# A change to a kernel

A Trainium2 kernel in Tile. Each change is traced through the code before it is run; then its result is given, and at the end why.

## The inputs

From the reference program:

~~~python
kernel_name = 'mk_hybrid_d1_jaxref_r4_895a68'
~~~

The reference program's inputs, by name, type and shape:

~~~text
L0_attn_a_x: float32 [2, 2048, 256]
L0_attn_a_wq: float32 [256, 256]
L0_attn_a_wk: float32 [256, 256]
L0_attn_a_wv: float32 [256, 256]
L0_attn_a_wo: float32 [256, 256]
L0_attn_b_Wqk: float32 [256, 512]
L0_attn_b_bqk: float32 [512]
L0_attn_b_Wgate: float32 [256, 16]
L0_attn_b_bgate: float32 [16]
L0_attn_b_Wproj: float32 [256, 256]
L0_attn_b_bproj: float32 [256]
L0_ffn_gate_w: float32 [8, 256]
L0_ffn_w1: float32 [8, 256, 256]
L0_ffn_w2: float32 [8, 256, 256]
~~~

## The kernel

This version passes the check below. Parts that the changes do not touch are left out, as marked.

~~~python
from contextlib import ExitStack
import concourse.bass as bass
import concourse.tile as tile
from concourse import mybir
from concourse._compat import with_exitstack
F32 = mybir.dt.float32
I32 = mybir.dt.int32
BF16 = mybir.dt.bfloat16
AF = mybir.ActivationFunctionType
ALU = mybir.AluOpType
AX = mybir.AxisListType
PSUM = bass.MemoryType.PSUM
DRAM = bass.MemoryType.DRAM
P = 128
B, S, D = 2, 2048, 256
N = B * S
NT = N // P
GT = 4
NG = NT // GT
GW = GT * P
BG = NG // B
NC = D // P
H, HD = 16, 16
HW = HD + 1
EPS_LN = 1e-5
EPS_ATTN = 1e-6
# ... lines 27 to 31 left out
PAD = 256
# ... lines 33 to 41 left out
TOK = D4 + D + H
ORDERED = {mybir.EngineType.PE, mybir.EngineType.Activation, mybir.EngineType.DVE, mybir.EngineType.Pool}
STEPS = [2.0 * 4.0**-i for i in range(13)] + [2.0**-24]
def _constants():
# ... lines 46 to 48 left out
    parts, first, two = {}, {}, {}
# ... lines 50 to 81 left out
    at, all_parts, cols = {}, [], 0
# ... lines 83 to 88 left out
        at[place] = (begin, cols - begin)
    return np.ascontiguousarray(np.concatenate(all_parts, 1)), at
@with_exitstack
def hybrid_kernel(ctx: ExitStack, tc: tile.TileContext, x, wq, wk, wv, wo, wqk, bqk, wgate, bgate, wproj, bproj,
                  gate_wt, w1t, w2t, consts, out, at):
    nc = tc.nc
    cpool = ctx.enter_context(tc.tile_pool(name="const", bufs=1))
# ... lines 96 to 102 left out
    def part(t, name):
        o, n = at[name]
        return t[:, o : o + n]
# ... lines 106 to 109 left out
    cst = constants(cpool, "parts", F32, nc.scalar)
    two = constants(cpool, "two", BF16, nc.gpsimd)
    def con(name):
        return part(cst, name)
    ident = con("ident")
# ... lines 115 to 117 left out
    xg = []
# ... lines 119 to 141 left out
        for to, n in ((0, C4), (C4, P - C4)):
# ... lines 143 to 147 left out
    nc.sync.dma_start(out=bt_sb[:, 0 : D4 + D], in_=bqk[C4 : 2 * D].partition_broadcast(P))
    nc.sync.dma_start(out=bt_sb[:, D4 + D : TOK], in_=bgate.partition_broadcast(P))
    bproj_sb = cpool.tile([P, D], F32, name="bproj_sb")
    nc.sync.dma_start(out=bproj_sb, in_=bproj.partition_broadcast(P))
    class Norm:
        def __init__(self, pool, xin):
            self.xin = xin
            self.stats = pool.tile([P, GT, 6], F32, name="ln_stats", tag="ln_stats")
            self.mv = pool.tile([P, GT, 2], F32, name="ln_mv", tag="ln_mv")
            self.rstd = pool.tile([P, GT], F32, name="ln_rstd", tag="ln_rstd")
        def measure(self, i):
            nc.vector.bn_stats(self.stats[:, i, :], self.xin[:, i, :])
            nc.vector.bn_aggr(self.mv[:, i, :], self.stats[:, i, :])
        def scale(self):
            nc.vector.tensor_scalar_add(self.rstd, self.mv[:, :, 1], EPS_LN)
            nc.gpsimd.tensor_tensor(self.rstd, self.rstd, con("neg_half"), ALU.pow)
        def apply(self, xn, i):
            nc.vector.tensor_scalar(xn[:, i, 0:D], self.xin[:, i, :], self.mv[:, i, 0:1], self.rstd[:, i : i + 1],
                                    ALU.subtract, ALU.mult)
    def layernorm(pool, xin, xn):
        norm = Norm(pool, xin)
        for i in range(GT):
            norm.measure(i)
        norm.scale()
        for i in range(GT):
            norm.apply(xn, i)
    def transposed(pool, psum, xn, copies=None):
        xnT = pool.tile([P, NC, GW], F32, name="xnT", tag="xnT")
        for c in range(NC):
            pt = psum.tile([P, GW], F32, name="xnT_ps", tag="mm")
            for i in range(GT):
                nc.tensor.transpose(pt[:, i * P : (i + 1) * P], xn[:, i, c * P : (c + 1) * P], ident)
            if c and copies is None:
                nc.vector.tensor_copy(xnT[:, c, :], pt)
# ... lines 182 to 200 stand in the diff
            fst = constants(one, "first", F32, nc.scalar)
            wk_sb, wq_sb, wv_sb, wo_sb = (weight(w, f"{n}_sb", D, nc.scalar, one)
                                          for w, n in ((wk, "wk"), (wq, "wq"), (wv, "wv"), (wo, "wo")))
            pool = st.enter_context(tc.tile_pool(name="la", bufs=2))
            spool = st.enter_context(tc.tile_pool(name="la_st", bufs=2))
            mm = st.enter_context(tc.tile_pool(name="la_mm", bufs=2, space=PSUM))
            sc = st.enter_context(tc.tile_pool(name="la_sc", bufs=1, space=PSUM))
            po = st.enter_context(tc.tile_pool(name="la_o", bufs=1, space=PSUM))
            pkv = st.enter_context(tc.tile_pool(name="la_kv", bufs=1, space=PSUM))
            nil = zeros[:, 0:1].to_broadcast([P, GW])
            vms = []
            for n in range(3):
# ... lines 213 to 362 stand in the diff
        for k in range(N, NROW, P):
            nc.sync.dma_start(out=rows[k : k + P, :], in_=zeros)
            nc.sync.dma_start(out=acc[k : k + P, :], in_=zeros[:, 0:D])
        acc_t = acc[0:N, :].rearrange("(g n p) d -> g p n d", p=P, n=GT)
        rows_t = rows[0:N, :].rearrange("(g n p) d -> g p n d", p=P, n=GT)
        pool = st.enter_context(tc.tile_pool(name=f"mr_{name}", bufs=1))
        score = pool.tile([P, 2, NT // 2, E], F32, name="score")
        class Route:
            def __init__(self, g, psum):
                self.g, self.psum = g, psum
                self.norm = Norm(pool, xg[g])
            def store(self):
                nc.sync.dma_start(out=acc_t[self.g], in_=xg[self.g])
            def normalize(self):
                self.xr = pool.tile([P, GT, XR], F32, name="xr", tag="xr")
                for i in range(GT):
                    self.norm.apply(self.xr, i)
            def transposes(self, copies=None):
                self.xnT = transposed(pool, self.psum, self.xr, copies)
            def logits(self):
                lt_ps = self.psum.tile([P, P], F32, name="lt_ps", tag="mm")
                for c in range(NC):
                    for i in range(GT):
                        nc.tensor.matmul(lt_ps[32 * i : 32 * i + 32, :], gate_sb[:, c, :],
                                         self.xnT[:, c, i * P : (i + 1) * P], start=(c == 0), stop=(c == NC - 1))
                self.lt = pool.tile([P, P], F32, name="lt", tag="lt")
                nc.scalar.copy(self.lt, lt_ps)
            def probabilities(self):
                l_ps = self.psum.tile([P, GT, 32], F32, name="l_ps", tag="mm")
                nc.tensor.transpose(l_ps.rearrange("p i r -> p (i r)"), self.lt, ident)
                l_ps = l_ps[:, :, 0:E]
                mx = pool.tile([P, GT], F32, name="r_max", tag="r_max")
                nc.vector.reduce_max(mx, l_ps, axis=AX.X)
                ex = pool.tile([P, GT, E], F32, name="r_exp", tag="r_exp")
                nc.vector.tensor_tensor(ex, l_ps, mx.unsqueeze(2).to_broadcast([P, GT, E]), ALU.subtract)
                nc.scalar.activation(ex, ex, AF.Exp)
                self.ex = ex
            def normalized(self):
                ex = self.ex
                sums = pool.tile([P, GT], F32, name="r_sum", tag="r_sum")
                nc.vector.reduce_sum(sums, ex, axis=AX.X)
                nc.vector.reciprocal(sums, sums)
                self.pr = pool.tile([P, GT, E], F32, name="probs", tag="probs")
                nc.vector.tensor_tensor(self.pr, ex, sums.unsqueeze(2).to_broadcast([P, GT, E]), ALU.mult)
                nc.gpsimd.tensor_copy(self.xr[:, :, D:XR], self.pr)
                nc.sync.dma_start(out=rows_t[self.g], in_=self.xr)
            def pairs(self):
                mine = self.pr.unsqueeze(3).to_broadcast([P, GT, E, E])
                theirs = self.pr.unsqueeze(2).to_broadcast([P, GT, E, E])
                bef = pool.tile([P, GT, 2, E, E], F32, name="bef", tag="bef")
                tie = pool.tile([P, GT, E, E], F32, name="tie", tag="tie")
                nc.vector.tensor_tensor(bef[:, :, 0], theirs, mine, ALU.is_gt)
                nc.vector.tensor_tensor(tie, theirs, mine, ALU.is_equal)
                nc.gpsimd.tensor_tensor(tie.rearrange("p i a b -> p i (a b)"), tie.rearrange("p i a b -> p i (a b)"),
                                        con("earlier").unsqueeze(1).to_broadcast([P, GT, E * E]), ALU.mult)
                nc.gpsimd.tensor_tensor(bef[:, :, 0], bef[:, :, 0], tie, ALU.add)
                nc.gpsimd.tensor_tensor(bef[:, :, 1], bef[:, :, 0], theirs, ALU.mult)
                self.bef = bef
            def ranks(self):
                both = pool.tile([P, GT, 2, E], F32, name="both", tag="both")
                nc.vector.reduce_sum(both, self.bef, axis=AX.X)
                rank, front = both[:, :, 0, :], both[:, :, 1, :]
                nc.vector.tensor_scalar(front, front, THRESHOLD, -16.0, ALU.is_ge, ALU.mult)
                nc.vector.scalar_tensor_tensor(rank, rank, 1.0, self.pr, ALU.add, ALU.subtract)
                g = self.g
# ... lines 428 to 450 stand in the diff
        with ExitStack() as st:
            pool = st.enter_context(tc.tile_pool(name=f"mx_{name}", bufs=2))
            one = st.enter_context(tc.tile_pool(name=f"mo_{name}", bufs=1))
            mm = st.enter_context(tc.tile_pool(name=f"mm_{name}", bufs=4, space=PSUM))
            yp = st.enter_context(tc.tile_pool(name=f"my_{name}", bufs=2, space=PSUM))
            sm = st.enter_context(tc.tile_pool(name=f"ms_{name}", bufs=2, space=PSUM))
            r_ps = sm.tile([P, 2, P], F32, name="r_ps", tag="sm")
            for h in range(2):
                nc.tensor.transpose(r_ps[:, h, :], score[:, h].rearrange("p t e -> p (t e)"), ident)
            R = one.tile([P, 2 * P], F32, name="R")
            nc.vector.tensor_copy(R, r_ps.rearrange("p h t -> p (h t)"))
            thr = one.tile([P, 1], F32, name="thr")
            nc.vector.memset(thr, -8.0)
            hit = one.tile([P, 2 * P], BF16, name="hit")
            steps = con("thirds").rearrange("p (i k) -> p i k", k=3)
            def total(cols, lhs, n=1):
                t_ps = sm.tile([P, n], F32, name="t_ps", tag="sm")
                nc.tensor.matmul(t_ps, lhs, cols, start=True, stop=True)
                return t_ps
            for i, d in enumerate(STEPS):
                cand = pool.tile([P, 3], F32, name="cand", tag="cand")
                nc.vector.tensor_scalar(cand, steps[:, i, :], thr, None, ALU.add)
                n_in = pool.tile([P, 3], BF16, name="n_in", tag="n_in")
                for k in range(3):
                    nc.vector.tensor_scalar(hit, R, cand[:, k : k + 1], None, ALU.is_ge, ALU.add,
# ... lines 476 to 479 left out
                nc.vector.tensor_scalar(got, cnt, float(CAP), None, ALU.is_ge, ALU.add, accum_out=up)
                nc.vector.scalar_tensor_tensor(thr, up, d, thr, ALU.mult, ALU.add)
            n_gt = one.tile([P, 1], BF16, name="n_gt")
            keep = one.tile([P, 2 * P], F32, name="keep")
            nc.vector.tensor_scalar(keep, R, thr, None, ALU.is_gt, ALU.add, accum_out=n_gt)
            eq = one.tile([P, 2 * P], F32, name="eq")
            nc.vector.tensor_scalar(eq, R, thr, None, ALU.is_equal)
            nil = zeros[:, 0:1].to_broadcast([P, 2 * P])
            run = one.tile([P, 2 * P], F32, name="run")
            last = one.tile([P, 2], BF16, name="last")
# ... lines 490 to 505 left out
            s_ps = sm.tile([P, 2, P], F32, name="s_ps", tag="sm")
            for h in range(2):
                nc.tensor.transpose(s_ps[:, h, :], run[:, h * P : (h + 1) * P], ident)
            slot = one.tile([P, 2 * P], I32, name="slot")
# ... lines 510 to 517 left out
            w_ps = [mm.tile([P, 2, 4, 16], F32, name=f"w_ps{q}", tag="mm") for q in range(2)]
# ... lines 519 to 564 left out
            for e in range(E):
# ... lines 566 to 577 left out
                for b in range(GT):
                    y_ps = yp.tile([P, D], F32, name="y_ps", tag="y")
# ... lines 580 to 584 left out
                    add = nc.gpsimd.indirect_dma_start(
# ... lines 586 to 589 left out
                    for other in added:
                        tc.add_manual_dep(add.ins, other.ins.name, landed, reason="sums of the expert before")
# ... lines 592 to 594 left out
    def windowed_attention(src, added, route):
        src_t = src[0:N, :].rearrange("(g n p) d -> g p n d", p=P, n=GT)
        with ExitStack() as st:
            one = st.enter_context(tc.tile_pool(name="wa_one", bufs=1))
            pool = st.enter_context(tc.tile_pool(name="wa", bufs=2))
            kpool = st.enter_context(tc.tile_pool(name="wa_k", bufs=2))
            mm = st.enter_context(tc.tile_pool(name="wa_mm", bufs=2, space=PSUM))
            sc = st.enter_context(tc.tile_pool(name="wa_sc", bufs=1, space=PSUM))
            pp = st.enter_context(tc.tile_pool(name="wa_pt", bufs=2, space=PSUM))
            vms = []
            for n in range(3):
                vm = one.tile([P, GT, 2, H4 // 2, 2, HD], F32, name=f"wvm{n}")
# ... lines 607 to 615 left out
            class Group:
                def __init__(self, g):
                    self.g, self.first = g, g % BG == 0
                    self.past = groups.get(g - 1)
                def begin(self):
                    self.norm = Norm(pool, xg[self.g])
                def normalize(self):
                    self.xn = pool.tile([P, GT, D], F32, name="wa_xn", tag="xn", bufs=1)
                    for i in range(GT):
                        self.norm.apply(self.xn, i)
                    nc.gpsimd.tensor_tensor(xg[self.g], xg[self.g], bproj_sb.unsqueeze(1).to_broadcast([P, GT, D]),
                                            ALU.add)
                def transposes(self):
                    self.xnT = transposed(pool, mm, self.xn, "ACT")
                    self.tk = kpool.tile([P, GT, TOK], F32, name="tk", tag="tk")
                    self.own = self.tk[:, :, D4 + C4 : D4 + D]
# ... lines 632 to 677 left out
                def gates_begin(self):
                    self.gl = gl = pool.tile([P, GT, H], F32, name="gl", tag="gl")
                    gm = pool.tile([P, GT], F32, name="gm", tag="gm")
                    logits = self.tk[:, :, D4 + D : TOK]
# ... lines 682 to 732 left out
            class Tile:
                def __init__(self, g, i):
                    self.g, self.i, self.t = g, i, (g % BG) * GT + i
                def scores(self):
                    i, t = self.i, self.t
                    kT, qm = groups[self.g].kT, groups[self.g].qm
                    tok = slice(i * P, (i + 1) * P)
# ... lines 740 to 747 left out
                    for n in range(2):
                        nc.tensor.matmul(sn[:, n].rearrange("p h c -> p (h c)"), ident_bf,
                                         mask_sb[:, on + n * 256 : on + n * 256 + 256], start=True, stop=False,
                                         skip_group_check=True)
                    nc.tensor.matmul(sb, ident_bf, mask_sb[:, ob : ob + 256], start=True, stop=False,
                                     skip_group_check=True)
# ... lines 754 to 766 left out
                    nc.tensor.matmul(sb, qm[96:P, 1, tok], kT[96:P, k0 - P : k0 + P], start=False, stop=True,
                                     skip_group_check=True)
                def maxima(self):
# ... lines 770 to 775 left out
                    self.den = pool.tile([P, H4], F32, name="wden", tag="wden")
# ... lines 777 to 784 left out
                def transpose(self, k):
                    o, w = ((0, 3), (3, 4), (7, 2))[k]
                    skip = max(0, 2 - self.t) if k == 0 else max(0, 1 - self.t) if k == 1 else 0
                    ps = pp.tile([P, w, P], F32, name="pt_ps", tag="pt")
                    for n in range(skip, w):
                        nc.tensor.transpose(ps[:, n, :], self.pr[:, (o + n) * P : (o + n + 1) * P], ident)
                    pt = pool.tile([P, w, P], F32, name="pt", tag=f"pt{k}")
                    nc.scalar.copy(pt[:, skip:w, :], ps[:, skip:w, :])
                    if k == 0:
                        self.pts = []
                    self.pts.append(pt)
# ... lines 796 to 803 left out
                def others(self):
                    og = groups[self.g].og
                    self.o_ps = pp.tile([P, 3, P], F32, name="wo_ps", tag="pt")
                    nc.tensor.transpose(self.o_ps[:, 1, :], og[:, self.i, 0:P], ident)
                    nc.tensor.transpose(self.o_ps[:, 2, :], self.cb, ident)
                    self.cT = pool.tile([P, 2, P], F32, name="cT", tag="cT")
                    nc.scalar.copy(self.cT, self.o_ps[:, 1:3, :])
                def values(self):
                    g, i, t, o_ps, pts = self.g, self.i, self.t, self.o_ps, self.pts
                    vb = groups[g].vb
                    def va(back):
                        n = g * GT + i - back
                        return vms[n // GT % 3][:, n % GT]
                    nc.tensor.transpose(o_ps[0:R4, 0, :], groups[g].og[:, i, P:D4], ident)
                    def weigh(pair, par, v, p, q, start):
                        nc.tensor.matmul(o_ps[R4 + 32 * pair : R4 + 32 * pair + 32, 0, q],
                                         v[:, par, pair].rearrange("p s e -> p (s e)"), p, start=start, stop=True,
                                         skip_group_check=True)
                    everyone = slice(0, P)
                    far = [(0, 2 - n, pts[0][:, n, :]) for n in range(3) if t >= 2 - n]
                    far += [(1, 1 - n, pts[1][:, n, :]) for n in range(2) if t >= 1 - n]
                    near = [(par, half) for par in range(2) for half in range(2)]
                    for k in range(5):
                        if k < len(far):
                            par, back, p = far[k]
                            weigh(0, par, va(back), p, everyone, k == 0)
                        if k < 4:
                            par, half = near[k]
                            q = slice(64 * half, 64 * half + 64)
                            for pair, pt in ((1, pts[1][:, 2 + par, q]), (2, pts[2][:, par, q])):
                                weigh(pair, par, va(0) if half else vb[:, i], pt, q, k == 0)
                    nc.vector.tensor_tensor(self.cT[:, 1, :], o_ps[:, 0, :], self.cT[:, 1, :], ALU.mult)
                def project(self):
                    y_ps = mm.tile([P, D], F32, name="pj_ps", tag="mm")
                    for c in range(NC):
                        nc.tensor.matmul(y_ps, self.cT[:, c, :], wproj_sb[:, c, :], start=(c == 0), stop=(c == NC - 1))
# ... lines 840 to 852 stand in the diff
                    last.transpose(0)
                    last.transpose(1)
                    last.coefficients()
                    call(groups, last.g, "sum_values", last.i)
                if i == 0:
                    call(groups, g, "softmax_begin")
                if now:
                    now.scores()
                if last:
                    last.transpose(2)
                if now:
                    now.maxima()
                    now.exponentials((2, 3))
                if i == 0:
                    call(groups, coming, "keys_before")
                    call(groups, g, "softmax_end")
                    if coming + 1 < NG:
                        groups[behind] = Group(behind)
                elif i == 1:
                    call(routes, past, "normalize")
                    call(routes, past - 1, "pairs")
                elif i == 2:
                    call(groups, coming, "gates_begin")
                    measure(groups, behind, 2, 3)
                    if behind in groups:
                        groups[behind].norm.scale()
                    call(routes, past - 1, "ranks")
                else:
                    call(groups, behind, "normalize")
                    call(groups, coming, "sum_scores", 0)
                    call(groups, coming, "sum_scores", 1)
                for n in ((0, 1), (2,), (3,), ())[i]:
                    call(groups, g, "weigh_values", n)
# ... lines 886 to 924 left out
            for g in range(NG):
                load = nc.sync.dma_start(out=xg[g], in_=src_t[g])
                for add in added:
                    tc.add_manual_dep(load.ins, add.ins.name, landed, reason="sums of the last expert")
            with tc.manual_schedule(engines=ORDERED):
# ... lines 930 to 949 left out
                last = None
                for g in range(NG):
                    for i in range(GT):
                        now = Tile(g, i)
                        slot(g, i, now, last)
                        last = now
# ... lines 956 to 961 left out
    with ExitStack() as st:
        route, rows, score = router(st, mid, "a")
        linear_attention(route)
        added = experts(mid, "a", rows, score)
    with ExitStack() as st:
        route, rows, score = router(st, out, "b")
        windowed_attention(mid, added, route)
        experts(out, "b", rows, score)
def kernel(**inputs):
# ... lines 971 to 976 left out
    consts, at = _constants()
# ... lines 978 to 985 left out
    arrays, args = {}, []
    for name, v in given.items():
        v = np.ascontiguousarray(v)
        arrays[f"in_{name}"] = v
        args.append(nc.dram_tensor(f"in_{name}", v.shape, mybir.dt.from_np(v.dtype), kind="ExternalInput").ap())
# ... lines 991 to 995 left out
~~~

## The check

Each version is built for the chip and then run in the instruction-level simulator with its race detector on. The run must end, and the outputs must be finite and agree with the reference within bounds. A version can fail by a data race, a semaphore race, a deadlock, NaN or inf, wrong values, a read of memory that it has not written, or a refusal by the build. The simulator fills memory that was never written with NaN and refuses most reads of bytes that still belong to an earlier tile. Tile gives a tile its slot at its first write; tiles of one tag take their slots in the order in which the code first writes them, while other ready work may be reordered; a deadlock over slots is found when the kernel is built.

## Change 1, to the kernel above

~~~diff
--- before.py
+++ after.py
@@ -182,19 +182,13 @@
             else:
                 nc.scalar.copy(xnT[:, c, :], pt)
         return xnT
-    class Queue:
-        def __init__(self):
-            self.items = []
-        def step(self):
-            while self.items:
-                try:
-                    next(self.items[0])
-                    return
-                except StopIteration:
-                    self.items.pop(0)
-        def flush(self):
-            while self.items:
-                self.step()
+    def call(of, g, name, *args):
+        if g in of:
+            getattr(of[g], name)(*args)
+    def measure(of, g, *tiles):
+        if g in of:
+            for i in tiles:
+                of[g].norm.measure(i)
     def linear_attention(route):
         with ExitStack() as st:
             one = st.enter_context(tc.tile_pool(name="la_one", bufs=1))
@@ -213,150 +207,239 @@
                 vm = one.tile([P, 544], F32, name=f"vm{n}")
                 nc.gpsimd.memset(vm, 0.0)
                 vms.append(vm)
-            def feature(dst, ps):
-                r = pool.tile([P, GW], F32, name="f_relu", tag="f_relu")
-                e = pool.tile([P, GW], F32, name="f_exp", tag="f_exp")
-                nc.scalar.activation(r, ps, AF.Relu)
-                nc.scalar.activation(e, ps, AF.Exp)
-                nc.vector.scalar_tensor_tensor(dst, e, 1.0, r, ALU.min, ALU.add)
-            def project(xnT, w, hf):
-                ps = mm.tile([P, GW], F32, name="qk_ps", tag="mm")
-                for c in range(NC):
-                    nc.tensor.matmul(ps, w[:, c, hf * P : (hf + 1) * P], xnT[:, c, :],
-                                     start=(c == 0), stop=(c == NC - 1))
-                return ps
-            zs = {}
-            def prepare(g):
-                xn = pool.tile([P, GT, D], F32, name="la_xn", tag="xn", bufs=1)
-                layernorm(pool, xg[g], xn)
-                xnT = transposed(pool, mm, xn)
-                yield
-                kT = pool.tile([P, 2, GW], F32, name="kT", tag="kT")
-                z = pool.tile([P, 2, GW], F32, name="z", tag="z", bufs=1)
-                zl = pool.tile([P, 2], F32, name="z_last", tag="z_last")
-                zs[g] = zl
-                for hf in range(2):
-                    feature(kT[:, hf, :], project(xnT, wk_sb, hf))
-                    init = 0.0 if g % BG == 0 else zs[g - 1][:, hf : hf + 1]
-                    nc.vector.tensor_tensor_scan(z[:, hf, :], kT[:, hf, :], nil, init, ALU.add, ALU.add)
-                nc.gpsimd.tensor_copy(zl, z[:, :, GW - 1])
-                yield
-                qT = pool.tile([P, 2, GW], F32, name="qT", tag="qT", bufs=1)
-                for hf in range(2):
-                    feature(qT[:, hf, :], project(xnT, wq_sb, hf))
-                    nc.gpsimd.tensor_tensor(z[:, hf, :], qT[:, hf, :], z[:, hf, :], ALU.mult)
-                yield
-                d_ps = mm.tile([P, P], F32, name="den_ps", tag="mm")
-                hr = part(fst, "head_rows").rearrange("p (h r) -> p h r", h=2)
-                for hf in range(2):
+            groups, routes = {}, {}
+            class Group:
+                def __init__(self, g):
+                    self.g = g
+                    self.norm = Norm(pool, xg[g])
+                def normalize(self):
+                    self.xn = pool.tile([P, GT, D], F32, name="la_xn", tag="xn", bufs=1)
                     for i in range(GT):
-                        nc.tensor.matmul(d_ps[32 * i : 32 * i + 32, :], hr[:, hf, :], z[:, hf, i * P : (i + 1) * P],
-                                         start=(hf == 0), stop=(hf == 1))
-                den = pool.tile([P, P], F32, name="den", tag="den")
-                nc.vector.tensor_scalar_add(den, d_ps, EPS_ATTN)
-                nc.vector.reciprocal(den, den)
-                yield
-                rh = part(fst, "row_heads").rearrange("p (i h c) -> p i h c", i=GT, h=2)
-                qd = pool.tile([P, 2, GW], F32, name="qd", tag="qd")
-                for hf in range(2):
-                    r_ps = mm.tile([P, GW], F32, name="rden_ps", tag="mm")
+                        self.norm.apply(self.xn, i)
+                def transposes(self):
+                    self.xnT = transposed(pool, mm, self.xn)
+                def project(self, w, hf):
+                    ps = mm.tile([P, GW], F32, name="qk_ps", tag="mm")
+                    for c in range(NC):
+                        nc.tensor.matmul(ps, w[:, c, hf * P : (hf + 1) * P], self.xnT[:, c, :],
+                                         start=(c == 0), stop=(c == NC - 1))
+                    r = pool.tile([P, GW], F32, name="f_relu", tag="f_relu")
+                    e = pool.tile([P, GW], F32, name="f_exp", tag="f_exp")
+                    nc.scalar.activation(r, ps, AF.Relu)
+                    nc.scalar.activation(e, ps, AF.Exp)
+                    return r, e
+                def feature(self, dst):
+                    r, e = self.begun
+                    nc.vector.scalar_tensor_tensor(dst, e, 1.0, r, ALU.min, ALU.add)
+                def keys(self, hf):
+                    if hf == 0:
+                        self.kT = pool.tile([P, 2, GW], F32, name="kT", tag="kT")
+                        self.z = pool.tile([P, 2, GW], F32, name="z", tag="z", bufs=1)
+                        self.zl = pool.tile([P, 2], F32, name="z_last", tag="z_last")
+                    self.begun = self.project(wk_sb, hf)
+                def key_sums(self, hf):
+                    self.feature(self.kT[:, hf, :])
+                    init = 0.0 if self.g % BG == 0 else groups[self.g - 1].zl[:, hf : hf + 1]
+                    nc.vector.tensor_tensor_scan(self.z[:, hf, :], self.kT[:, hf, :], nil, init, ALU.add, ALU.add)
+                    if hf == 1:
+                        nc.gpsimd.tensor_copy(self.zl, self.z[:, :, GW - 1])
+                def queries(self, hf):
+                    if hf == 0:
+                        self.qT = pool.tile([P, 2, GW], F32, name="qT", tag="qT", bufs=1)
+                    self.begun = self.project(wq_sb, hf)
+                def products(self, hf):
+                    self.feature(self.qT[:, hf, :])
+                    nc.gpsimd.tensor_tensor(self.z[:, hf, :], self.qT[:, hf, :], self.z[:, hf, :], ALU.mult)
+                def normalizers(self):
+                    d_ps = mm.tile([P, P], F32, name="den_ps", tag="mm")
+                    hr = part(fst, "head_rows").rearrange("p (h r) -> p h r", h=2)
+                    for hf in range(2):
+                        for i in range(GT):
+                            nc.tensor.matmul(d_ps[32 * i : 32 * i + 32, :], hr[:, hf, :],
+                                             self.z[:, hf, i * P : (i + 1) * P], start=(hf == 0), stop=(hf == 1))
+                    self.den = pool.tile([P, P], F32, name="den", tag="den")
+                    nc.vector.tensor_scalar_add(self.den, d_ps, EPS_ATTN)
+                    nc.vector.reciprocal(self.den, self.den)
+                def divide(self):
+                    rh = part(fst, "row_heads").rearrange("p (i h c) -> p i h c", i=GT, h=2)
+                    self.qd = qd = pool.tile([P, 2, GW], F32, name="qd", tag="qd")
+                    r_ps = [mm.tile([P, GW], F32, name="rden_ps", tag="mm") for _ in range(2)]
+                    for k in range(GT):
+                        for hf in range(2):
+                            i = (k + hf) % GT
+                            rows = slice(32 * i, 32 * i + 32)
+                            nc.tensor.matmul(r_ps[hf][:, i * P : (i + 1) * P], rh[rows, i, hf, :], self.den[rows, :],
+                                             start=True, stop=True)
+                    for hf in range(2):
+                        nc.vector.tensor_tensor(qd[:, hf, :], r_ps[hf], self.qT[:, hf, :], ALU.mult)
+                    self.qm = qm = pool.tile([P, 2, 2, GW], F32, name="qm", tag="qm")
+                    for par in range(2):
+                        o = at["parity"][0] + par
+                        nc.scalar.activation(qm[:, par, :, :], qd, AF.Copy, scale=cst[:, o : o + 1])
+            carried = {"state": None, "sums": None}
+            class Tile:
+                def __init__(self, g, i):
+                    self.g, self.i = g, i
+                    self.tok = slice(i * P, (i + 1) * P)
+                def scores(self):
+                    own, tok = groups[self.g], self.tok
+                    s_ps = [sc.tile([P, 4, P], F32, name=f"s_ps{j}", tag=f"sc{j}") for j in range(4)]
+                    for hf in range(2):
+                        for j in range(4):
+                            rows = slice(32 * j, 32 * j + 32)
+                            nc.tensor.matmul(s_ps[j][:, 2 * hf : 2 * hf + 2, :], own.kT[rows, hf, tok],
+                                             own.qm[rows, :, hf, tok], start=True, stop=True)
+                    causal = part(fst, "causal").unsqueeze(1).to_broadcast([P, 4, P])
+                    self.at_sb = []
+                    for j in range(4):
+                        a = pool.tile([P, 4, P], F32, name="a_sb", tag=f"a{j}")
+                        if j == 3:
+                            raw = pool.tile([P, 4, P], F32, name="a_raw", tag="a_raw")
+                            nc.scalar.copy(raw, s_ps[j])
+                            nc.gpsimd.tensor_tensor(a, raw, causal, ALU.mult)
+                        else:
+                            nc.vector.tensor_tensor(a, s_ps[j], causal, ALU.mult)
+                        self.at_sb.append(a)
+                def values(self):
+                    own, tok = groups[self.g], self.tok
+                    v_ps = mm.tile([P, D], F32, name="v_ps", tag="mm")
+                    for c in range(NC):
+                        nc.tensor.matmul(v_ps, own.xnT[:, c, tok], wv_sb[:, c, :], start=(c == 0), stop=(c == NC - 1))
+                    self.vm = vm = vms[(self.g * GT + self.i) % 3]
+                    for par in range(2):
+                        to = vm[:, par * D : par * D + D].rearrange("p (q s e) -> p q s e", s=2, e=HD)
+                        nc.scalar.copy(to[:, :, par, :],
+                                       v_ps.rearrange("p (q s e) -> p q s e", s=2, e=HD)[:, :, par, :])
+                    k_ps = mm.tile([P, NC, P], F32, name="kt_ps", tag="mm")
+                    for hf in range(2):
+                        nc.tensor.transpose(k_ps[:, hf, :], own.kT[:, hf, tok], ident)
+                    self.kt = pool.tile([P, NC, P], F32, name="k_tok", tag="k_tok")
+                    nc.scalar.copy(self.kt, k_ps)
+                def outputs(self):
+                    g, i, vm = self.g, self.i, self.vm
+                    qd = groups[g].qd
+                    first = g % BG == 0 and i == 0
+                    last = g % BG == BG - 1 and i == GT - 1
+                    oT_ps = po.tile([P, 2, P], F32, name="oT_ps", tag="oT")
+                    if not first:
+                        for hf in range(2):
+                            nc.tensor.matmul(oT_ps[:, hf, :], carried["state"][:, hf, :], qd[:, hf, self.tok],
+                                             start=(hf == 0), stop=False, skip_group_check=True)
+                    for hf in range(2):
+                        for par in range(2):
+                            for j in range(4):
+                                o = par * D + (4 * hf + j) * 32
+                                nc.tensor.matmul(oT_ps[32 * j : 32 * j + 32, hf, :], vm[:, o : o + 32],
+                                                 self.at_sb[j][:, 2 * hf + par, :],
+                                                 start=(first and hf == 0 and par == 0), stop=(hf == 1 and par == 1),
+                                                 skip_group_check=True)
+                    self.oT = pool.tile([P, NC, P], F32, name="oT", tag="oT")
+                    nc.scalar.copy(self.oT, oT_ps)
+                    if not last:
+                        if first:
+                            carried["sums"] = pkv.tile([P, 2, P], F32, name="st_ps", tag="kv")
+                        st_ps = carried["sums"]
+                        pairs = vm.rearrange("p (a b) -> p a b", a=2)[:, :, 0:D].rearrange(
+                            "p a (q s e) -> p q a s e", s=2, e=HD)[:, :, :, 0, :]
+                        for hf in range(2):
+                            nc.tensor.matmul(st_ps[:, hf, :].rearrange("p (q a e) -> p q a e", a=2, e=HD),
+                                             self.kt[:, hf, :], pairs[:, 4 * hf : 4 * hf + 4, :, :],
+                                             start=(first and hf == 0), stop=True, skip_group_check=True)
+                        carried["state"] = state = spool.tile([P, 2, P], F32, name="state", tag="state")
+                        nc.vector.tensor_tensor(state, st_ps,
+                                                part(fst, "heads").unsqueeze(1).to_broadcast([P, 2, P]), ALU.mult)
+                def project(self):
+                    y_ps = mm.tile([P, D], F32, name="wo_ps", tag="mm")
+                    for c in range(NC):
+                        nc.tensor.matmul(y_ps, self.oT[:, c, :], wo_sb[:, c, :], start=(c == 0), stop=(c == NC - 1))
+                    x = xg[self.g][:, self.i, :]
+                    nc.vector.tensor_tensor(x, y_ps, x, ALU.add)
+            def slot(g, i, now, last):
+                coming, behind, past = g + 1, g + 2, g - 1
+                if now:
+                    now.scores()
+                if i == 1:
+                    call(groups, coming, "key_sums", 1)
+                elif i == 2:
+                    call(groups, coming, "products", 1)
+                elif i == 3:
+                    call(groups, coming, "divide")
+                if now:
+                    now.values()
+                if i == 0:
+                    call(routes, past - 1, "probabilities")
+                elif i == 1:
+                    call(routes, past, "normalize")
+                    call(routes, past - 1, "pairs")
+                elif i == 2:
+                    call(routes, past - 1, "ranks")
+                    measure(groups, behind, 2, 3)
+                    if behind in groups:
+                        groups[behind].norm.scale()
+                else:
+                    call(groups, behind, "normalize")
+                if last:
+                    last.outputs()
+                if i == 0:
+                    call(groups, coming, "keys", 0)
+                elif i == 1:
+                    call(groups, coming, "queries", 0)
+                elif i == 2:
+                    call(routes, past, "transposes")
+                else:
+                    call(routes, past, "logits")
+                if last:
+                    last.project()
+                    if last.i == 0:
+                        routes[last.g] = route(last.g, mm)
+                    measure(routes, last.g, last.i)
+                    if last.i == GT - 1:
+                        routes[last.g].store()
+                        routes[last.g].norm.scale()
+                if i == 0:
+                    call(routes, past - 1, "normalized")
+                    call(groups, coming, "key_sums", 0)
+                    call(groups, coming, "keys", 1)
+                    if coming + 1 < NG:
+                        groups[behind] = Group(behind)
+                elif i == 1:
+                    call(groups, coming, "products", 0)
+                    call(groups, coming, "queries", 1)
+                    measure(groups, behind, 0, 1)
+                elif i == 2:
+                    call(groups, coming, "normalizers")
+                else:
+                    call(groups, behind, "transposes")
+            with tc.manual_schedule(engines=ORDERED):
+                for g in range(2):
+                    groups[g] = own = Group(g)
+                    measure(groups, g, *range(GT))
+                    own.norm.scale()
+                    own.normalize()
+                    if g == 0:
+                        own.transposes()
+                        own.keys(0)
+                        own.key_sums(0)
+                        own.keys(1)
+                        own.key_sums(1)
+                        own.queries(0)
+                        own.products(0)
+                        own.queries(1)
+                        own.products(1)
+                groups[0].normalizers()
+                groups[1].transposes()
+                groups[0].divide()
+                last = None
+                for g in range(NG):
                     for i in range(GT):
-                        nc.tensor.matmul(r_ps[:, i * P : (i + 1) * P], rh[:, i, hf, :], den, start=True, stop=True)
-                    nc.vector.tensor_tensor(qd[:, hf, :], r_ps, qT[:, hf, :], ALU.mult)
-                qm = pool.tile([P, 2, 2, GW], F32, name="qm", tag="qm")
-                for par in range(2):
-                    o = at["parity"][0] + par
-                    nc.scalar.activation(qm[:, par, :, :], qd, AF.Copy, scale=cst[:, o : o + 1])
-                yield xnT, kT, qd, qm
-            def scores(n, i, xnT, kT, qd, qm):
-                tok = slice(i * P, (i + 1) * P)
-                s_ps = [sc.tile([P, 4, P], F32, name=f"s_ps{j}", tag=f"sc{j}") for j in range(4)]
-                for hf in range(2):
-                    for j in range(4):
-                        rows = slice(32 * j, 32 * j + 32)
-                        nc.tensor.matmul(s_ps[j][:, 2 * hf : 2 * hf + 2, :], kT[rows, hf, tok], qm[rows, :, hf, tok],
-                                         start=True, stop=True)
-                causal = part(fst, "causal").unsqueeze(1).to_broadcast([P, 4, P])
-                at_sb = []
-                for j in range(4):
-                    a = pool.tile([P, 4, P], F32, name="a_sb", tag=f"a{j}")
-                    if j == 3:
-                        raw = pool.tile([P, 4, P], F32, name="a_raw", tag="a_raw")
-                        nc.scalar.copy(raw, s_ps[j])
-                        nc.gpsimd.tensor_tensor(a, raw, causal, ALU.mult)
-                    else:
-                        nc.vector.tensor_tensor(a, s_ps[j], causal, ALU.mult)
-                    at_sb.append(a)
-                v_ps = mm.tile([P, D], F32, name="v_ps", tag="mm")
-                for c in range(NC):
-                    nc.tensor.matmul(v_ps, xnT[:, c, tok], wv_sb[:, c, :], start=(c == 0), stop=(c == NC - 1))
-                vm = vms[n % 3]
-                for par in range(2):
-                    to = vm[:, par * D : par * D + D].rearrange("p (q s e) -> p q s e", s=2, e=HD)
-                    nc.scalar.copy(to[:, :, par, :],
-                                   v_ps.rearrange("p (q s e) -> p q s e", s=2, e=HD)[:, :, par, :])
-                k_ps = mm.tile([P, NC, P], F32, name="kt_ps", tag="mm")
-                for hf in range(2):
-                    nc.tensor.transpose(k_ps[:, hf, :], kT[:, hf, tok], ident)
-                kt = pool.tile([P, NC, P], F32, name="k_tok", tag="k_tok")
-                nc.scalar.copy(kt, k_ps)
-                return at_sb, kt, vm
-            def outputs(g, i, qd, at_sb, kt, vm, state, st_ps):
-                first = g % BG == 0 and i == 0
-                last = g % BG == BG - 1 and i == GT - 1
-                tok = slice(i * P, (i + 1) * P)
-                oT_ps = po.tile([P, 2, P], F32, name="oT_ps", tag="oT")
-                if not first:
-                    for hf in range(2):
-                        nc.tensor.matmul(oT_ps[:, hf, :], state[:, hf, :], qd[:, hf, tok], start=(hf == 0), stop=False,
-                                         skip_group_check=True)
-                for hf in range(2):
-                    for par in range(2):
-                        for j in range(4):
-                            o = par * D + (4 * hf + j) * 32
-                            nc.tensor.matmul(oT_ps[32 * j : 32 * j + 32, hf, :], vm[:, o : o + 32],
-                                             at_sb[j][:, 2 * hf + par, :],
-                                             start=(first and hf == 0 and par == 0), stop=(hf == 1 and par == 1),
-                                             skip_group_check=True)
-                if not last:
-                    if first:
-                        st_ps = pkv.tile([P, 2, P], F32, name="st_ps", tag="kv")
-                    pairs = vm.rearrange("p (a b) -> p a b", a=2)[:, :, 0:D].rearrange(
-                        "p a (q s e) -> p q a s e", s=2, e=HD)[:, :, :, 0, :]
-                    for hf in range(2):
-                        nc.tensor.matmul(st_ps[:, hf, :].rearrange("p (q a e) -> p q a e", a=2, e=HD), kt[:, hf, :],
-                                         pairs[:, 4 * hf : 4 * hf + 4, :, :],
-                                         start=(first and hf == 0), stop=True, skip_group_check=True)
-                    state = spool.tile([P, 2, P], F32, name="state", tag="state")
-                    nc.vector.tensor_tensor(state, st_ps, part(fst, "heads").unsqueeze(1).to_broadcast([P, 2, P]), ALU.mult)
-                oT = pool.tile([P, NC, P], F32, name="oT", tag="oT")
-                nc.scalar.copy(oT, oT_ps)
-                y_ps = mm.tile([P, D], F32, name="wo_ps", tag="mm")
-                for c in range(NC):
-                    nc.tensor.matmul(y_ps, oT[:, c, :], wo_sb[:, c, :], start=(c == 0), stop=(c == NC - 1))
-                nc.vector.tensor_tensor(xg[g][:, i, :], y_ps, xg[g][:, i, :], ALU.add)
-                return state, st_ps
-            *_, ready = prepare(0)
-            state = st_ps = pending = None
-            routing = Queue()
-            for g in range(NG):
-                xnT, kT, qd, qm = ready
-                coming = prepare(g + 1) if g + 1 < NG else iter(())
-                for i in range(GT):
-                    now = (g, i, qd, *scores(g * GT + i, i, xnT, kT, qd, qm))
-                    ready = next(coming, ready)
-                    if pending is not None:
-                        state, st_ps = outputs(*pending, state, st_ps)
-                    if i == 0 and g:
-                        routing.items.append(route(g - 1, mm).steps())
-                    ready = next(coming, ready)
-                    routing.step()
-                    if i == GT - 1:
-                        routing.step()
-                    pending = now
-            outputs(*pending, state, st_ps)
-            routing.items.append(route(NG - 1, mm).steps())
-            routing.flush()
+                        now = Tile(g, i)
+                        slot(g, i, now, last)
+                        last = now
+                slot(NG, 0, None, last)
+                for i in range(1, GT):
+                    slot(NG, i, None, None)
+                for i in range(GT - 1):
+                    slot(NG + 1, i, None, None)
     landed = mybir.DependencyInfo(mybir.DependencyClass.Sync, mybir.DependencyReason.DATA)
     def router(st, acc, name):
         rows = dpool.tile([NROW, XR], F32, name=f"rows_{name}")
@@ -428,23 +511,6 @@
                 half = score[:, :, g * GT // 2 : (g + 1) * GT // 2, :].rearrange("p h t e -> p t h e")
                 nc.vector.tensor_tensor(half, front.rearrange("p (t h) e -> p t h e", h=2),
                                         rank.rearrange("p (t h) e -> p t h e", h=2), ALU.subtract)
-            def steps(self):
-                self.store()
-                for i in range(GT):
-                    self.norm.measure(i)
-                self.norm.scale()
-                self.normalize()
-                yield
-                self.transposes()
-                yield
-                self.logits()
-                yield
-                self.probabilities()
-                self.normalized()
-                self.pairs()
-                yield
-                self.ranks()
-                yield
         return Route, rows, score
     def experts(acc, name, rows, score):
         table = dpool.tile([E, CAP], I32, name=f"table_{name}")
@@ -840,13 +906,6 @@
                     x = xg[self.g][:, self.i, :]
                     nc.vector.tensor_tensor(x, y_ps, x, ALU.add)
             groups, routes = {}, {}
-            def call(of, g, name, *args):
-                if g in of:
-                    getattr(of[g], name)(*args)
-            def measure(of, g, *tiles):
-                if g in of:
-                    for i in tiles:
-                        of[g].norm.measure(i)
             def slot(g, i, now, last):
                 coming, behind, past = g + 1, g + 2, g - 1
                 if last:
~~~

### Trace

1. The hunks.
- Hunk 1: `Queue` goes; `call` and `measure` move up to kernel scope. No buffers.
- Hunk 2: `prepare`, `scores` and `outputs` become `Group` and `Tile` methods, driven by `slot` under `tc.manual_schedule(engines=ORDERED)`. It touches PSUM tag `mm` (2 slots), `sc0..3`, `oT`, `kv`; tags `xn`, `z`, `qT` (1 slot); `f_relu`, `f_exp`, `kT`, `xnT`, `qd`, `qm`, `z_last`, `a0..3`, `k_tok`, `ln_*` (2 slots); the router pool (1 slot a tag). `divide` holds two `r_ps` tiles and contracts over 32 rows.
- Hunk 3: `Route.steps` goes.
- Hunk 4: the local `call` and `measure` of `windowed_attention` go; the same bodies remain through hunk 1.

2. Constants: NT = 32, NG = 8, BG = 4, GW = 512. PSUM banks in linear attention: `mm` 2, `sc` 4, `oT` 1, `kv` 1, which makes 8 as before. Two live `r_ps` tiles fit the two `mm` slots.

3. `divide`, values. The old line was `matmul(r_ps[:, i*P:(i+1)*P], rh[:, i, hf, :], den)` over 128 rows; the new one takes `rows = slice(32*i, 32*i+32)`. `normalizers` writes token tile i's denominators into `d_ps[32*i : 32*i+32, :]`, so `den[rows, :]` is exactly tile i's block. The old sum could be right only if `rh[:, i]` selects those rows, since the other rows hold other tiles' reciprocals. The body of `row_heads` is left out. Both operands start at partition 32i, a legal tile row.

4. `divide`, banks. The matmuls run back to back on PE with `i = (k + hf) % GT`:
- k=0: (bank A, row tile 0), (bank B, row tile 1)
- k=1: (A, row 1), (B, row 2)
- k=2: (A, row 2), (B, row 3)
- k=3: (A, row 3), (B, row 0)

Each output `r_ps[hf][:, i*P:(i+1)*P]` spans all 128 partitions, 128 fp32 columns, so all four quadrants of one bank. `r_ps[0]` is a single [128, 512] fp32 tile, one 2 KiB bank, and receives writes from row tiles 0, 1, 2, 3. The same holds for `r_ps[1]`.

5. Does anything order the write (A, row 0) against (A, row 1)? One matmul lies between them, (B, row 1). The Trainium skill, "PSUM — Partial Sum Buffer", states that different row tiles may not access one bank at the same time and that software must synchronise them; it reports the collision error at four or more fp32 columns. The Trainium skill, "TensorE: Matmul & The Clock Gate", states that matmuls start and end in program order, but that those on different row groups run concurrently, a few nanoseconds apart. Program order of starts and ends does not make the first finish before the third starts. The second matmul shares row tile 1 with the third, which at most holds the third behind the second; it names no completion of the first. Tile gives two TensorE instructions queue order only, and no `add_manual_dep` or cross-engine reader lies between these eight matmuls. The contrast is `scores`: there each row tile j writes its own tile `s_ps[j]` with tag `sc{j}`, four banks. `divide` has two banks for four row tiles. The writes to bank A from rows 0 and 1 have no synchronisation: a bank conflict, first met at `groups[0].divide()` in the prologue.

6. Accumulation flags in `divide`: every matmul has `start=True, stop=True` on its own columns; clearing bits leaves earlier data, and all four column blocks of each tile get written over k = 0..3. No value fault from the flags.

7. Could a slot deadlock at build come earlier? Tag `mm` in slot(g, 0): `v_ps`, `k_ps`, `l_ps`, keys 0 `ps`, `y_ps`, keys 1 `ps`. Each tile's readers are issued directly after its writers (`l_ps` by `reduce_max` and the subtract in `probabilities`). With engines in program order, the tile two back is always fully read by earlier instructions. In `divide`, A and B reuse slots of earlier tiles whose readers precede them. No cycle here.

8. `f_relu`/`f_exp` and `begun`. For coming group: keys 0 then `key_sums 0` in slot 0; keys 1 at the end of slot 0, `key_sums 1` at the start of slot 1; queries 0 then `products 0` in slot 1; queries 1, then `products 1` in slot 2. Every `begun` is consumed before it is replaced.

9. One-slot tags. `z(g+1)` is first written in slot(g, 0); `z(g)` was last read by `normalizers` in slot(g-1, 2). `qT(g+1)` is written in slot(g, 1); `qT(g)` was last read by `divide` in slot(g-1, 3). `xn(g+2)` is written in slot(g, 3), after `transposes` of g+1 in slot(g-1, 3). In the prologue `xn(1)` follows `transposes` of group 0. All readers come first.

10. Two-slot tags. `xnT(g+2)` is written at the end of slot(g, 3) and needs `xnT(g)` free; its last reader is `now.values()` earlier in that slot. `qd(g+1)` in slot(g, 3) needs `qd(g-1)`, last read by `last.outputs()` in slot(g, 0). `kT(g+1)` in slot(g, 0) needs `kT(g-1)`, last read in slot(g-1, 3). `zl(g)` is written in slot(g-1, 1) and read in slot(g, 0) and (g, 1); `zl(g+1)` takes the other slot. `vms[n % 3]` is read one tile later, rewritten three later.

11. Router pool, one slot each. Route g is made in slot(g, 1) and `measure` writes `ln_stats`, `ln_mv` late in that slot. `mv(g-1)` and `rstd(g-1)` are last read by `normalize` of `past` earlier in slot(g, 1), so the slot frees in order. `rstd(g)` is written in slot(g+1, 0). `xr(g)` in slot(g+1, 1) needs `xr(g-1)`, whose DMA is issued in `normalized`, slot(g+1, 0). `pr(g)` in slot(g+2, 0) follows `ranks(g-1)` in slot(g+1, 2). `lt(g)` in slot(g+1, 3) follows `probabilities(g-1)` in slot(g+1, 0). The order holds throughout.

12. Ends of the loop. Group 7 is made in slot(5, 0), since `coming + 1 = 7 < 8`. slot(8, 0) runs `outputs` and `project` for tile (7, 3), then `store` and `scale` of route 7. slot(8, 1..3) give `normalize`, `transposes`, `logits`; slot(9, 0..2) give `probabilities`, `normalized`, `pairs`, `ranks`. All eight routes finish. `store` comes after the fourth `project` of its group, and `measure` follows each tile's add into `xg`.

13. `outputs` moves the `oT` copy ahead of the `st_ps` matmuls; `oT` and `kv` are separate banks. `carried["sums"]` is renewed at g = 4, i = 0 with `first`, as before.

14. Weighing. Slots, write-before-read and values close in steps 6 to 13, so neither a build deadlock nor a stale read precedes the run. The one open fault is step 5: matmuls from different row tiles write the bank of `r_ps[hf]` with queue order only, in the first `divide`. The doubt is whether the interposed matmul on the other bank counts as enough ordering for the detector; the stagger through `(k + hf) % GT` aims at that, but no printed line waits on completion. The forecast is a PSUM bank conflict reported as a race.

Verdict before the run: it fails with a data race (chance of passing: 42 in 100).

### Result

The version failed with a data race.

~~~text
PsumBankConflict: PSUM bank conflict (core 0): PE WRITE(rden_ps_283) and the earlier PE WRITE(rden_ps_283) both use PSUM bank 0, partitions 0-31, and nothing orders them: the earlier instruction is PE instruction #33 and engine PE is only synchronized with PE instructions through #32. PSUM collision: two Tensor Engine matmuls from different row tiles (stationary operands at SBUF partitions 0 and 32, tiling mode 32x128) write the same PSUM bank quadrant (partitions 0-127 and 0-127) without ordering. The PE array runs different row tiles of one tiling mode concurrently; on trn2 this is NRT error 1004 (PSUM_COLLISION) at 4 or more fp32 columns per matmul and silently wrong sums at 1-2 columns.
Prior Instruction I-285 :  PE Matmult wait:S[Activation_49]>=10 out=[dt.float32@rden_ps_283_set:[[512, 128], [1, 128]]] in=[dt.float32@den_266_set:[[128, 32], [1, 128]], dt.float32@cst_first_131_set+320:[[1344, 32], [1, 128]]] start_tensor_calc=True stop_tensor_calc=True tile_size=(32, 128) tile_position=(0, 0) 
Current Instruction I-287 :  PE Matmult out=[dt.float32@rden_ps_283_set+128:[[512, 128], [1, 128]]] in=[dt.float32@den_266_set+4096:[[128, 32], [1, 128]], dt.float32@cst_first_131_set+43584:[[1344, 32], [1, 128]]] start_tensor_calc=True stop_tensor_calc=True tile_size=(32, 128) tile_position=(32, 0) 
~~~

## Trying a fix

Step 5 found this fault. In `divide`, I-285 and I-287 are k=0 and k=1 on `r_ps[0]`: row tiles 0 and 32, one bank, PE known only through #32. All writes to a bank need one row tile; restoring the 128-row contraction supplies it without more banks.

~~~diff
--- before.py
+++ after.py
@@ -268,6 +268,5 @@
                         for hf in range(2):
                             i = (k + hf) % GT
-                            rows = slice(32 * i, 32 * i + 32)
-                            nc.tensor.matmul(r_ps[hf][:, i * P : (i + 1) * P], rh[rows, i, hf, :], self.den[rows, :],
+                            nc.tensor.matmul(r_ps[hf][:, i * P : (i + 1) * P], rh[:, i, hf, :], self.den,
                                              start=True, stop=True)
                     for hf in range(2):
~~~

All eight matmuls now span the whole row dimension, so no two row tiles meet in a bank. The operands are those of the version that passed, and `normalizers` writes all 128 rows of `den`, so values should hold. The two `mm` slots and the eight banks are unchanged. The remaining risk is a fault in the new slot order that the early stop hid; steps 7 to 12 found none. Chance of passing: 88 in 100.

The patched version passed the check.

The pass confirms that the full-height contraction removes the conflict and that values and slots hold in the simulator; the patched version was not run on a chip. The patch cures the fault but gives up the 32-row contraction, while the stagger of `i` stays. "All writes to a bank need one row tile" is too strong: a real wait between the writes would also do. The full height is also not the only way to give each bank one row tile: a PSUM tile per row tile, as in `scores`, does the same.

## Why change 1 failed

The rule is in the Trainium skill, "PSUM — Partial Sum Buffer": different row tiles must not write one bank at once, and software has to order them; Tile adds only queue order. Before the change each matmul contracted over all 128 rows, so the same matmuls, then in `prepare`, had no separate row tiles. A chip is exposed too: that page reports error 1004 at four or more fp32 columns, and these matmuls write 128.

The trace in hindsight. Steps 4 and 5 decided it and named the reported pair: bank A from row tiles 0 and 1, one matmul apart. The result settles the doubt of step 14: the interposed matmul on the other bank does not count as ordering. The patched version keeps the schedule and passes, which agrees with steps 7 to 13 in the simulator. Step 3 rested on the left-out body of `row_heads`; the values of the 32-row form were not run to a comparison. The message does not name the call, but its PE instruction #33 fits step 5's placing in the prologue's `groups[0].divide()`: the printed prologue puts 32 transposes and matmuls before it.

To carry over. When a change cuts a matmul's contraction to slices of the rows, list for each matmul its row tile and its PSUM bank. Two different row tiles of one tiling mode writing one bank quadrant need a real wait or an explicit drain between them, or separate PSUM tiles; alternating between two banks orders nothing.
